# A change to a kernel

A Trainium2 kernel in raw Bass. Each change is traced through the code before it is run; then its result is given, and at the end why.

## The inputs

The reference program's inputs, by name, type and shape:

~~~text
L0_attn_a_x: float32 [1, 1024, 256]
L0_attn_a_W_in: float32 [256, 1024]
L0_attn_a_conv_w: float32 [512, 1, 3]
L0_attn_a_conv_b: float32 [512]
L0_attn_a_W_x: float32 [512, 160]
L0_attn_a_W_dt: float32 [128, 512]
L0_attn_a_b_dt: float32 [512]
L0_attn_a_A_log: float32 [512, 16]
L0_attn_a_D: float32 [512]
L0_attn_a_W_out: float32 [512, 256]
L0_attn_b_Wq: float32 [256, 2048]
L0_attn_b_bq: float32 [2048]
L0_attn_b_Wk: float32 [256, 2048]
L0_attn_b_bk: float32 [2048]
L0_attn_b_Wv: float32 [256, 2048]
L0_attn_b_bv: float32 [2048]
L0_attn_b_Wo: float32 [2048, 256]
L0_attn_b_bo: float32 [256]
L0_ffn_lut: float32 [16]
L0_ffn_gate_idx: int32 [688, 256]
L0_ffn_up_idx: int32 [688, 256]
L0_ffn_down_idx: int32 [256, 688]
~~~

## The kernel

This version passes the check below. Parts that the changes do not touch are left out, as marked.

~~~python
from contextlib import ExitStack
import numpy as np
import concourse.bass as bass
from concourse import mybir
ALU = mybir.AluOpType
ACT = mybir.ActivationFunctionType
F32 = mybir.dt.float32
F32R = mybir.dt.float32r
BF16 = mybir.dt.bfloat16
I32 = mybir.dt.int32
AX_X = mybir.AxisListType.X
P = 128
BANK = 512
SLAB = 256
EPS = 1e-5
# ... lines 16 to 18 left out
        self.nc, self.at, self.end = nc, start, end
    def tile(self, name, shape, dtype=F32):
        size = {F32: 4, F32R: 4, I32: 4, BF16: 2}[dtype]
        for n in shape[1:]:
            size *= n
        t = self.nc.alloc_sbuf_tensor_at(name, list(shape), dtype, offset=self.at)
        self.at += (size + 31) // 32 * 32
        assert self.at <= self.end, (name, self.at, self.end)
        return t
    def pair(self, name, shape):
        return self.tile(name + "_hi", shape, F32R), self.tile(name + "_lo", shape, F32R)
# ... lines 30 to 32 left out
):
    TOK, DM = x.shape
    DI = conv_b.shape[0]
    NS = A_log.shape[1]
    R = W_dt.shape[0]
    HD = Wq.shape[1]
    DH = P
    NH = HD // DH
    INTER = gate_idx_T.shape[1]
    NLUT = lut.shape[0]
    NT = TOK // P
    KD = DM // P
    CT = DI // P
    NB = TOK // BANK
    FM = (INTER + P - 1) // P
    FREM = INTER - (FM - 1) * P
    NP = NH // 2
    SCALE = float(1.0 / np.sqrt(np.float32(DH)))
    assert R == P and NT == 8 and KD == 2 and CT == 4 and NB == 2 and NS == 16 and NLUT == 16
    MW = [min(P, INTER - m * P) for m in range(FM)]
    with ExitStack() as ctx:
        sem = lambda name: ctx.enter_context(nc.semaphore(name))
        psum = ctx.enter_context(nc.psum_tensor("psum", [P, 8, BANK], F32))
        base = (nc.sbuf_base + 31) // 32 * 32
        top = nc.sbuf_usable_end // 32 * 32
# ... lines 58 to 63 left out
        half_neg = keep.tile("half_neg", [P, NT])
        ones_col = keep.tile("ones_col", [P, 1])
        stats = keep.tile("stats", [P, NT, 6])
        mean_var = keep.tile("mean_var", [P, NT, 2])
        var_eps = keep.tile("var_eps", [P, NT])
        rstd = keep.tile("rstd", [P, NT])
# ... lines 70 to 77 left out
        bq_t = keep.tile("bq_t", [P, NH])
# ... lines 79 to 81 left out
        lut_row = keep.tile("lut_row", [P, NLUT])
        lut_step = keep.tile("lut_step", [P, NLUT // 2])
        res = keep.tile("res", [P, NT, DM])
        xn_at = keep.at
        xn = keep.tile("xn", [P, NT, DM])
        xnT = keep.pair("xnT", [P, KD, TOK])
        def cursor(at, end=top):
            return SbufPlan(nc, at, end)
# ... lines 90 to 93 left out
        xc = mp.tile("xc", [P, CT, TOK])
        inner_hi_t = mp.tile("inner_hi", [P, CT, TOK], F32R)
        raws = mp.at
        inner = (inner_hi_t, mp.tile("inner_lo", [P, CT, TOK], F32R))
# ... lines 98 to 101 left out
        building = mp.at
        sz2 = mp.tile("sz2", [P, CT, TOK])
# ... lines 104 to 113 stand in the diff
        win_raw = pre.tile("win_raw", [P, KD, 2 * DI])
        win = pre.pair("win", [P, KD, 2 * DI])
        taps = [pre.tile(f"taps{i}", [P, TOK]) for i in range(2)]
        tanh_xz = [pre.tile(f"tanh_xz{i}", [P, TOK]) for i in range(2)]
        assert pre.at <= top - 4 * P
# ... lines 119 to 131 stand in the diff
        wdn = fw.pair("wdn", [P, FM, DM])
        fp = cursor(keep.at, late)
        hid = [fp.pair(f"hid{i}", [P, FM, BANK]) for i in range(2)]
        f_tanh = [fp.tile(f"f_tanh{i}", [P, BANK]) for i in range(2)]
# ... lines 136 to 168 stand in the diff
        ln_stats, ln_mv, ln_rstd, ln_xn, ln_turned, ln_hi, ln_lo = (
# ... lines 170 to 177 stand in the diff
         weighed, y_added, y_read, inner_f, inner_hi, inner_lo, op_made, res1) = (
            sem(n) for n in (
# ... lines 180 to 183 left out
        gu_made, f_tanhed, f_gated, f_mult, hid_hi, hid_lo, dn_made, f_res = (
# ... lines 185 to 194 left out
        def product(e, acc, pairs, first=True, last=True):
# ... lines 196 to 201 left out
        def cut(pair, *ix):
            return tuple(t[ix] for t in pair)
        def split_hi_pool(e, hi, src):
            return e.tensor_scalar(hi, src, 1.0, 0.0, ALU.mult, ALU.add)
        def split_lo(e, lo, src, hi):
            return e.tensor_tensor(lo, src, f32(hi), ALU.subtract)
# ... lines 208 to 233 stand in the diff
        units_at = {}
        for n in range(NH * NT):
# ... lines 236 to 238 left out
        unit_no = {u: k for k, u in enumerate(all_units)}
# ... lines 240 to 245 stand in the diff
            return max((j + 1 for j in range(k) if unit_bank(j) == unit_bank(k)), default=0)
        def groups(i):
            return [(b, min(b + 4, i + 1)) for b in range(0, i + 1, 4)]
# ... lines 249 to 259 stand in the diff
                e.dma_start(f32(wgu[i][:]), wgu_dram[i]).then_inc(ld["wffn"], 16)
                e.dma_start(f32(wdn[i][:, 0:FM - 1]), wdn_dram[i][:, 0:FM - 1]).then_inc(ld["wffn"], 16)
                e.dma_start(f32(wdn[i][0:FREM, FM - 1]), wdn_dram[i][0:FREM, FM - 1]).then_inc(ld["wffn"], 16)
        def load_wq(e, k):
            if k >= 1:
# ... lines 265 to 270 stand in the diff
                e.wait_ge(w_split, 2 * n)
            cols = slice(r * 2 * DH, (r + 1) * 2 * DH)
            src = Wo[cols, :] if name == "wo" else (Wk if name == "wk" else Wv)[:, cols]
            e.dma_start(w_raw[:], src.rearrange("(k p) n -> p k n", p=P)).then_inc(ld["w"], 16)
        @block.sync
        def _(e):
# ... lines 277 to 290 left out
            for b in range(NBUILD + 2):
                if b < NBUILD:
                    _, _, src, parts, cols = builds[b]
                    if b >= 2:
                        e.wait_ge(bits_done, 4 * (b - 1))
                    e.dma_start(idx_t[b % 2][0:parts, 0:cols], src).then_inc(ld[f"idx{b % 2}"], 16)
# ... lines 297 to 326 stand in the diff
                e.dma_start(out_t[:, i], res[:, i]).then_inc(out_stored, 16)
            e.wait_ge(out_stored, 16 * NT)
        def pe_layer_norm(e, L):
            e.wait_ge(consts_made, 2)
            for g in range(NT // 2):
# ... lines 332 to 338 left out
                mm.then_inc(ln_turned, 1)
        def pe_mamba(e):
# ... lines 341 to 353 stand in the diff
                mm.then_inc(xz_made, 1)
            e.wait_ge(mw_hi, 2)
            e.wait_ge(mw_lo, 2)
# ... lines 357 to 381 left out
            def rows(s):
                for w in range(2):
                    b = 2 * s + w
                    if b == 0:
                        e.wait_ge(relu_done, CT)
                        e.wait_ge(softp_done, CT)
                        e.wait_ge(xd_lo, 2)
                    if b >= 2:
                        e.wait_ge(row_copied, b - 1)
                    col = w * NS + s % NS
                    for n in range(NB):
                        for part in range(2):
                            mm = e.matmul(psum[:, 4 + 2 * (b % 2) + n],
                                          ident_r[0:2 * NS, col:col + 1].broadcast_to([2 * NS, P]),
                                          bct[part][:, n * BANK:(n + 1) * BANK],
                                          start=part == 0, stop=part == 1)
# ... lines 398 to 406 stand in the diff
                    if s == NS:
# ... lines 408 to 424 left out
        def pe_ffn(e, f):
            Q = 2 * FM
            def gate_up(k):
# ... lines 428 to 433 stand in the diff
                         cut(xnT, slice(None), kt, slice(n * BANK, (n + 1) * BANK))) for kt in range(KD)])
                mm.then_inc(gu_made, 1)
            def down(i):
                n = i // 4
                e.wait_ge(hid_lo, Q * f + (n + 1) * FM)
                if i >= 2:
                    e.wait_ge(f_res, NT * f + i - 1)
                mm = product(e, psum[:, 6 + i % 2, 0:DM], [
                    (cut(hid[n], slice(0, MW[m]), m, slice((i % 4) * P, (i % 4 + 1) * P)),
# ... lines 443 to 449 stand in the diff
                down(i)
# ... lines 451 to 454 left out
        def pe_attention(e):
            def unit(u):
                kind, a, b = u
                k = unit_no[u]
# ... lines 459 to 468 stand in the diff
                    mm = product(e, acc, [
# ... lines 470 to 517 left out
            def values(n):
# ... lines 519 to 525 left out
                acc = psum[:, 6, 0:SLAB]
                vh = lambda j: cut(v2[h // 2 % 2], slice(None), j, slice((h % 2) * DH, (h % 2 + 1) * DH))
# ... lines 528 to 534 stand in the diff
            scores(1)
# ... lines 536 to 555 left out
        def turn_views(g):
            src = psum[:, 6 + g % 2].rearrange("p (t k c) -> p t k c", t=2, k=KD)
            dst = [t[:, :, g * 2 * P:(g + 1) * 2 * P].rearrange("p k (t c) -> p t k c", t=2) for t in xnT]
            return src, dst
# ... lines 560 to 564 left out
        def act_mamba(e):
# ... lines 566 to 573 left out
            def tanh(m):
# ... lines 575 to 579 left out
                else:
                    e.wait_ge(xz_made, m + 1)
                    nc.scalar.activation(tanh_xz[m % 2][:], two(m), ACT.Tanh, scale=0.5).then_inc(tanh_done, 1)
            def xc_high(m):
                e.wait_ge(gated, m + 1)
# ... lines 585 to 602 stand in the diff
                    nc.scalar.activation(dtin[0][:, 0, 0:TOK], two(2 * CT), ACT.Copy).then_inc(xd_hi, 1)
                else:
                    nc.scalar.activation(bct[0][:], two(2 * CT + 1)[0:2 * NS], ACT.Copy).then_inc(xd_hi, 1)
# ... lines 606 to 610 left out
            for c in range(CT):
# ... lines 612 to 621 left out
                nc.scalar.activation(t[:], t[:], ACT.Ln, bias=ones_col[:]).then_inc(softp_done, 1)
# ... lines 623 to 639 stand in the diff
                    if j >= 2:
# ... lines 641 to 654 stand in the diff
                n, m = divmod(k, FM)
# ... lines 656 to 659 left out
                nc.scalar.activation(f_tanh[k % 2][0:w], psum[0:w, 2 * (k % 3)], ACT.Tanh,
                                     scale=0.5).then_inc(f_tanhed, 1)
# ... lines 662 to 675 left out
            def unit(u):
                kind, a, b = u
                if kind not in "KV":
                    return
                k = unit_no[u]
                e.wait_ge(unit_made, k + 1)
                acc = psum[:, unit_bank(k)]
                if kind == "K":
                    nc.scalar.activation(unit_target(u, 0), acc, ACT.Identity,
                                         bias=bk_t[:, a:a + 1]).then_inc(unit_hi, 1)
                else:
                    nc.scalar.activation(unit_target(u, 0), acc, ACT.Copy).then_inc(unit_hi, 1)
# ... lines 688 to 732 left out
        def _(e):
# ... lines 734 to 747 left out
            act_attention(e)
# ... lines 749 to 789 stand in the diff
            def conv(m):
# ... lines 791 to 798 left out
            def gate(m):
                e.wait_ge(tanh_done, m + 1)
                src = taps[m % 2][:] if m < CT else two(m)
# ... lines 802 to 813 stand in the diff
                e.wait_ge(xd_hi, m + 1)
# ... lines 815 to 830 left out
            def scan(j):
                e.wait_ge(decay_done, j + 1)
                e.wait_ge(drive_done, j + 1)
                if j >= 3:
                    e.wait_ge(y_added, j - 2)
                nc.vector.tensor_tensor_scan(state[j % 3][:], decay[j % 2][:], drive[j % 2][:], 0.0,
                                             ALU.mult, ALU.add).then_inc(scanned, 1)
# ... lines 838 to 844 stand in the diff
                y = psum[:, 2 * (c % 2):2 * (c % 2) + 2].rearrange("p a b -> p (a b)")
                e.wait_ge(drive_done, 32 * (c // 2 + 1))
                nc.vector.scalar_tensor_tensor(out=dtu[:, c], in0=xc[:, c], scalar=dskip[:, c:c + 1], in1=y,
                                               op0=ALU.mult, op1=ALU.add).then_inc(y_read, 1)
# ... lines 849 to 862 stand in the diff
        own = [0]
        def dve_ffn(e, f):
            Q = 2 * FM
# ... lines 866 to 897 left out
        def dve_attention(e):
            def unit(u):
                kind, a, b = u
                k = unit_no[u]
# ... lines 902 to 910 stand in the diff
                    if a == 0:
# ... lines 912 to 934 left out
            def turned_lo(n):
                h, i = divmod(n, NT)
                for g, (a, b) in enumerate(groups(i)):
                    t = turned_before(n) + g
                    e.wait_ge(pT_hi, t + 1)
                    dst, src = turned_views(n, t, a, b)
                    nc.vector.tensor_tensor(dst[1], src, f32(dst[0]), ALU.subtract).then_inc(pT_lo, 1)
            def value_lo(n):
                s = n // 2
                e.wait_ge(oT_hi, s + 1)
                dst, src = value_views(s)
# ... lines 946 to 955 stand in the diff
                inverse(n)
# ... lines 957 to 969 left out
        def _(e):
# ... lines 971 to 978 left out
            nc.vector.tensor_scalar(convb_half[:], convb[:], 0.5, None, ALU.mult).then_inc(small_done, 1)
            e.wait_ge(consts_made, 3)
# ... lines 981 to 988 stand in the diff
            dve_layer_norm(e, 2, lambda i: (f_res, i + 1))
            dve_attention(e)
            dve_layer_norm(e, 3, lambda i: (unit_done, unit_no[("O", NP - 1, i // 2)] + 1))
# ... lines 992 to 1002 stand in the diff
        def pool_attention(e):
            def split(name, r):
                pair = {"wk": wk, "wv": wv, "wo": wo}[name]
                e.wait_ge(ld["w"], 8 * split_no[(name, r)])
                if r >= 1:
                    last = {"wk": ("K", 2 * r - 1, NB - 1), "wv": ("V", r - 1, NT // 2 - 1),
                            "wo": ("O", r - 1, NT // 2 - 1)}[name]
                    e.wait_ge(unit_made, unit_no[last] + 1)
                split_hi_pool(nc.gpsimd, pair[0][:], w_raw[:]).then_inc(w_split, 1)
                e.wait_ge(w_split, split_no[(name, r)] - 1)
# ... lines 1013 to 1034 stand in the diff
                split_lo(nc.gpsimd, lo, src, hi).then_inc(q_split, 1)
            def norm(n):
                h, i = divmod(n, NT)
# ... lines 1038 to 1049 stand in the diff
            norm(1)
# ... lines 1051 to 1068 stand in the diff
            nc.gpsimd.memset(causal[:], 0.0).then_inc(pool_own, 1)
            nc.gpsimd.memset(half_neg[:], -0.5).then_inc(consts_made, 1)
# ... lines 1071 to 1079 left out
            for k, (w, raw) in enumerate(((wx, wx_raw[:]), (wdt, wdt_raw[:]), (wout, wout_raw[:]))):
# ... lines 1081 to 1107 stand in the diff
            e.wait_ge(dtu_done, CT)
            for s in range(2 * NS):
                e.wait_ge(row_copied, 2 * s + 1)
                for c in range(2):
# ... lines 1112 to 1126 stand in the diff
    "L0_attn_a_x", "L0_attn_a_W_in", "L0_attn_a_conv_w", "L0_attn_a_conv_b", "L0_attn_a_W_x", "L0_attn_a_W_dt",
# ... lines 1128 to 1131 left out
def kernel(**inputs):
# ... lines 1133 to 1136 left out
    for name in INPUTS:
# ... lines 1138 to 1145 left out
        args.append(nc.dram_tensor("in_" + name, list(a.shape), mybir.dt.from_np(a.dtype), kind="ExternalInput").ap())
# ... lines 1147 to 1151 left out
~~~

## The check

Each version is built for the chip and then run in the instruction-level simulator with its race detector on. The run must end, and the outputs must be finite and agree with the reference within bounds. A version can fail by a data race, a semaphore race, a deadlock, NaN or inf, wrong values, a read of memory that it has not written, or a refusal by the build. The simulator fills memory that was never written with NaN and refuses most reads of bytes that still belong to an earlier tile. The race detector takes semaphore waits and drains, with what follows from them, as order. Queue order serves between TensorE's matmuls and transposes, except in the row-tile case below; on another engine it does not order a compute instruction's write after an earlier compute instruction's read, whatever the distance. It also counts as data races, when nothing orders them, two engines on one PSUM bank and 32-partition quadrant, reads included; two matmuls from different row tiles of one tiling mode into one bank and quadrant; and two Pool instructions in which different Q7 cores both read or both write the same 16 partitions, the cores being counted from each operand's start partition. A wait on an engine's compute instruction covers its earlier compute instructions. Most reads of SBUF or PSUM bytes last written under another tensor's name are refused, padding included.

## Change 1, to the kernel above

~~~diff
--- before.py
+++ after.py
@@ -104,10 +104,11 @@
         dt = mp.tile("dt", [P, CT, TOK])
         dtu = mp.tile("dtu", [P, CT, TOK])
         bp = cursor(building, mp.at)
-        idx_t = [bp.tile(f"idx{i}", [P, INTER], I32) for i in range(2)]
-        bit0, bit1, bit2, bit3 = (bp.tile(f"bit{i}", [P, INTER], I32) for i in range(4))
-        pick = [bp.tile(f"pick{i}", [P, INTER]) for i in range(NLUT // 2)]
-        whi, wlo = bp.pair("built", [P, INTER])
+        BW = INTER // 2
+        idx_t = [bp.tile(f"idx{i}", [P, BW], I32) for i in range(2)]
+        bits = [[bp.tile(f"bit{k}_{i}", [P, BW], I32) for k in range(4)] for i in range(2)]
+        pick = [[bp.tile(f"pick{k}_{i}", [P, BW]) for k in range(NLUT // 2)] for i in range(2)]
+        built = [bp.pair(f"built{i}", [P, BW]) for i in range(2)]
         bct = mp.pair("bct", [2 * NS, TOK])
         shared = mp.at
         pre = cursor(shared)
@@ -119,13 +120,13 @@
         dtin = win
         softp = taps
         sp = cursor(shared)
-        b_row = [sp.tile(f"b_row{i}", [P, TOK]) for i in range(2)]
-        c_row = [sp.tile(f"c_row{i}", [P, TOK]) for i in range(2)]
+        xn_rows = [xn[:, i * NT // 2:(i + 1) * NT // 2].rearrange("p t c -> p (t c)") for i in range(2)]
+        b_row = [sp.tile(f"b_row{i}", [P, TOK])[:] for i in range(2)] + [xn_rows[0]]
+        c_row = [sp.tile(f"c_row{i}", [P, TOK])[:] for i in range(2)] + [xn_rows[1]]
         decay = [sp.tile(f"decay{i}", [P, TOK]) for i in range(2)]
         drive = [sp.tile(f"drive{i}", [P, TOK]) for i in range(2)]
         state = [sp.tile(f"state{i}", [P, TOK]) for i in range(3)]
-        late = top - 4 * (KD * 2 * INTER + FM * DM) * 2 - 256
-        late = min(late, top - 4 * NH * TOK // 2 - 4 * KD * BANK - 64) // 32 * 32
+        late = (top - 4 * (KD * 2 * INTER + FM * DM) * 2 - 64) // 32 * 32
         assert late >= shared
         fw = cursor(late)
         wgu = fw.pair("wgu", [P, KD, 2 * INTER])
@@ -136,33 +137,42 @@
         f_gate = [fp.tile(f"f_gate{i}", [P, BANK]) for i in range(2)]
         f_prod = [fp.tile(f"f_prod{i}", [P, BANK]) for i in range(2)]
         HALF = TOK // 2
-        lp = cursor(late)
-        qT = lp.tile("qT", [P, NH, HALF])
-        wq_raw = lp.tile("wq_raw", [P, KD, BANK])
+        HTOK = TOK // NH
+        HH = HALF // HTOK
         ap_ = cursor(keep.at, late)
         kT = [ap_.pair(f"kT{i}", [P, TOK]) for i in range(2)]
         v2 = [ap_.pair(f"v2{i}", [P, NT, 2 * DH]) for i in range(2)]
-        q = [ap_.pair(f"q{i}", [P, TOK]) for i in range(2)]
+        probs = [ap_.tile(f"probs{i}", [P, TOK]) for i in range(2)]
+        neg_max, row_sum, row_inv = (ap_.tile(n, [P, NH, NT]) for n in ("neg_max", "row_sum", "row_inv"))
+        ap_.at = max(ap_.at, fp.at)
         w_raw = ap_.tile("w_raw", [P, KD, 2 * DH])
         wk = ap_.pair("wk", [P, KD, 2 * DH])
         wv = ap_.pair("wv", [P, KD, 2 * DH])
         wo = ap_.pair("wo", [P, 2, DM])
-        probs = [ap_.tile(f"probs{i}", [P, TOK]) for i in range(2)]
+        first = ap_.at
+        q = [ap_.pair(f"q{i}", [P, TOK]) for i in range(2)]
         pT = ap_.pair("pT", [P, NT, SLAB])
+        qstage0 = cursor(first, ap_.at).tile("qstage0", [P, HH, NH, HTOK])
+        first = ap_.at
         oT = [ap_.pair(f"oT{i}", [P, 2, TOK]) for i in range(2)]
-        neg_max, row_sum, row_inv = (ap_.tile(n, [P, NH, NT]) for n in ("neg_max", "row_sum", "row_inv"))
-        wqp = cursor(xn_at, xn_at + 4 * NT * DM)
-        wq = wqp.pair("wq", [P, KD, BANK])
+        wqp = cursor(first, ap_.at)
+        wq_raw = wqp.tile("wq_raw", [P, KD, BANK])
+        wq = [wqp.pair(f"wq{i}", [P, KD, BANK]) for i in range(2)]
+        qstage = [qstage0, cursor(late).tile("qstage1", [P, HH, NH, HTOK])]
+        q_raw = [xn[:, i * NT // 2:(i + 1) * NT // 2].rearrange("p t c -> p (t c)").rearrange(
+            "p (c t) -> p c t", c=NH) for i in range(2)]
         wgu_dram = [nc.dram_tensor(f"wgu_dram{i}", [P, KD, 2 * INTER], F32, kind="Internal").ap() for i in range(2)]
         wdn_dram = [nc.dram_tensor(f"wdn_dram{i}", [P, FM, DM], F32, kind="Internal").ap() for i in range(2)]
+        q_dram = nc.dram_tensor("q_dram", [NH, P, NH * HTOK], F32, kind="Internal").ap()
         ld = {n: sem("ld_" + n) for n in (
             "x", "win", "small", "lut", "bias", "wx", "wdt", "wout", "idx0", "idx1",
-            "wffn", "w", "wq")}
+            "wffn", "w", "wq", "q")}
+        q_stored = sem("q_stored")
         consts_made = sem("consts_made")
         ones_made = sem("ones_made")
         consts_cast = sem("consts_cast")
         out_stored = sem("out_stored")
-        spilled = sem("spilled")
+        spilled = [sem(f"spilled{i}") for i in range(2)]
         dve_own = sem("dve_own")
         act_own = sem("act_own")
         pool_own = sem("pool_own")
@@ -170,8 +180,8 @@
             sem(n) for n in ("ln_stats", "ln_mv", "ln_rstd", "ln_xn", "ln_turned", "ln_hi", "ln_lo"))
         win_hi, win_lo = sem("win_hi"), sem("win_lo")
         mw_hi, mw_lo = sem("mw_hi"), sem("mw_lo")
-        bits_done, pick_filled, weight_picked, weight_hi, weight_lo = (
-            sem(n) for n in ("bits_done", "pick_filled", "weight_picked", "weight_hi", "weight_lo"))
+        bits_done, act_picks, pool_picks, weight_picked, weight_hi, weight_lo = (
+            sem(n) for n in ("bits_done", "act_picks", "pool_picks", "weight_picked", "weight_hi", "weight_lo"))
         small_done = sem("small_done")
         (xz_made, tap_mid, conv_done, tanh_done, gated, xc_hi, xc_lo, xd_made, xd_hi, xd_lo, dtp_made,
          softp_done, relu_done, dt_done, dtu_done, row_made, row_copied, decay_done, drive_done, scanned,
@@ -208,26 +218,31 @@
         builds = []
         for kt in range(KD):
             for g, src in enumerate((gate_idx_T, up_idx_T)):
-                builds.append((wgu_dram, (slice(None), kt, slice(g * INTER, (g + 1) * INTER)),
-                               src[kt * P:(kt + 1) * P, :], P, INTER))
+                for c in range(0, INTER, BW):
+                    builds.append((wgu_dram, (slice(None), kt, slice(g * INTER + c, g * INTER + c + BW)),
+                                   src[kt * P:(kt + 1) * P, c:c + BW], P, BW))
         for m in range(FM):
             builds.append((wdn_dram, (slice(0, MW[m]), m, slice(None)), down_idx_T[m * P:m * P + MW[m], :], MW[m], DM))
         NBUILD = len(builds)
+        PICKS = NLUT // 2
+        ACT_PICKS = 3
         block = ctx.enter_context(nc.Block())
+        def all_spilled(e):
+            for i in range(2):
+                e.wait_ge(spilled[i], 32 * ((NBUILD + 1 - i) // 2))
         def step_units(n):
             h, i = divmod(n, NT)
             r, st = h // 2, (h % 2) * NT + i
             units = []
-            if r >= 1 and st < NT and st % 2:
-                units.append(("O", r - 1, st // 2))
-            if i in (0, 2) and h + 1 < NH:
-                units.append(("K", h + 1, i // 2))
-            if st >= NT and st % 2 and r + 1 < NP:
-                units.append(("V", r + 1, (st - NT) // 2))
-            if h == NH // 2 - 2 and i >= NT - 4:
-                units += [("Q", 1, 4 * (i - (NT - 4)) + c) for c in range(4)]
+            if i in (0, 1) and h + 1 < NH:
+                units.append(("K", h + 1, i))
+            for t in {2: (0,), 4: (1,), 6: (2, 3)}.get(i, ()):
+                if st < NT and r >= 1:
+                    units.append(("O", r - 1, t))
+                if st >= NT and r + 1 < NP:
+                    units.append(("V", r + 1, t))
             return units
-        first_units = [("Q", 0, c) for c in range(NH)]
+        first_units = [("Q", a, c) for a in range(2) for c in range(NH)]
         first_units += [("K", 0, s) for s in range(NB)] + [("V", 0, t) for t in range(NT // 2)]
         last_units = [("O", NP - 1, t) for t in range(NT // 2)]
         all_units = list(first_units)
@@ -240,6 +255,8 @@
         hi_no = {u: k for k, u in enumerate(u for u in all_units if u[0] in "KV")}
         wq_chunk = lambda u: u[1] * 4 + u[2] // 4
         def unit_bank(k):
+            if k < 2 * NH:
+                return k % 6
             middle = len(first_units) <= k < len(all_units) - len(last_units)
             return 7 if middle else 4 + k % 4
         def bank_free(k):
@@ -249,11 +266,8 @@
         def turned_before(n):
             h, i = divmod(n, NT)
             return 12 * h + (i if i <= 4 else 4 + 2 * (i - 4))
-        split_order = [("wk", 0), ("wv", 0)]
-        for r in range(NP):
-            if r + 1 < NP:
-                split_order += [("wk", r + 1), ("wv", r + 1)]
-            split_order.append(("wo", r))
+        split_order = [("wk", 0), ("wv", 0)] + [(w, r + (w != "wo")) for r in range(NP) for w in ("wk", "wv", "wo")
+                                                if r + (w != "wo") < NP]
         split_no = {k: 2 * n + 2 for n, k in enumerate(split_order)}
         def load_ffn_weights(e):
             for i in range(2):
@@ -265,6 +279,15 @@
                 e.wait_ge(wq_split, 2 * k)
             e.dma_start(wq_raw[:], Wq[:, (k % 4) * BANK:(k % 4 + 1) * BANK].rearrange(
                 "(k p) n -> p k n", p=P)).then_inc(ld["wq"], 16)
+        def store_q(e, half):
+            e.wait_ge(unit_done, unit_no[("Q", half, NH - 1)] + 1)
+            e.dma_start(q_dram.rearrange("h p n -> p h n")[:, half * HH:(half + 1) * HH],
+                        qstage[half][:].rearrange("p h c t -> p h (c t)")).then_inc(q_stored, 16)
+        def load_q(e, h):
+            e.wait_ge(q_stored, 16 * (h // HH + 1))
+            if h >= 2:
+                e.wait_ge(q_split, 4 * (h - 1))
+            e.dma_start(q_raw[h % 2].rearrange("p c t -> p (c t)"), q_dram[h]).then_inc(ld["q"], 16)
         def load_w(e, n):
             name, r = split_order[n]
             if n >= 1:
@@ -297,30 +320,32 @@
                 if b >= 2:
                     dram, where, _, parts, cols = builds[b - 2]
                     e.wait_ge(weight_lo, b - 1)
-                    for i, t in enumerate((whi, wlo)):
-                        e.dma_start(dram[i][where], f32(t[0:parts, 0:cols])).then_inc(spilled, 16)
-            e.wait_ge(spilled, 32 * NBUILD)
+                    for i, t in enumerate(built[b % 2]):
+                        e.dma_start(dram[i][where], f32(t[0:parts, 0:cols])).then_inc(spilled[b % 2], 16)
+            all_spilled(e)
             e.wait_ge(y_added, 4 * NS)
             load_ffn_weights(e)
-            e.wait_ge(f_res, NT)
+            e.wait_ge(op_made, NT)
             load_wq(e, 0)
             load_w(e, 0)
-            for k in range(1, 4):
+            load_wq(e, 1)
+            load_w(e, 1)
+            for k in range(2, 8):
                 load_wq(e, k)
-                if k == 1:
-                    load_w(e, 1)
-            before_wq = 3 * 3 + 2
-            for n in range(2, before_wq):
+                if k == 6:
+                    store_q(e, 0)
+            load_w(e, 2)
+            load_q(e, 0)
+            load_q(e, 1)
+            store_q(e, 1)
+            load_q(e, 2)
+            for n in range(3, len(split_order)):
                 load_w(e, n)
-            load_wq(e, 4)
-            load_w(e, before_wq)
-            load_wq(e, 5)
-            load_wq(e, 6)
-            load_w(e, before_wq + 1)
-            load_wq(e, 7)
-            for n in range(before_wq + 2, len(split_order)):
-                load_w(e, n)
-            e.wait_ge(q_split, 4 * NH)
+                if n % 3 == 0 and 2 * (n // 3) + 1 < NH:
+                    load_q(e, 2 * (n // 3) + 1)
+                if n % 3 == 2 and 2 * (n // 3) + 2 < NH:
+                    load_q(e, 2 * (n // 3) + 2)
+            e.wait_ge(q_stored, 32)
             load_ffn_weights(e)
             for i in range(NT):
                 e.wait_ge(f_res, NT + i + 1)
@@ -341,13 +366,14 @@
             slot = lambda n: 2 * (n % 3)
             e.wait_ge(win_hi, 1)
             e.wait_ge(win_lo, 1)
-            e.wait_ge(ln_lo, NT // 2)
             for m in range(2 * CT):
                 if 3 <= m < 3 + CT:
                     e.wait_ge(conv_done, m - 2)
                 if m >= 3 + CT:
                     e.wait_ge(gated, m - 2)
                 for n in range(NB):
+                    if m == 0:
+                        e.wait_ge(ln_lo, 2 * n + 2)
                     mm = product(e, psum[:, slot(m) + n], [
                         (cut(win, slice(None), k, slice(m * P, (m + 1) * P)),
                          cut(xnT, slice(None), k, slice(n * BANK, (n + 1) * BANK))) for k in range(KD)])
@@ -398,9 +424,10 @@
                     mm.then_inc(row_made, 1)
             e.wait_ge(consts_cast, 3)
             rows(0)
+            rows(1)
             for s in range(2 * NS):
-                if s + 1 < 2 * NS:
-                    rows(s + 1)
+                if s + 2 < 2 * NS:
+                    rows(s + 2)
                 for c in range(2):
                     j = 2 * s + c
                     e.wait_ge(weighed, j + 1)
@@ -428,6 +455,8 @@
                 n, m = divmod(k, FM)
                 if k >= 3:
                     e.wait_ge(f_mult, Q * f + k - 2)
+                if m == 0:
+                    e.wait_ge(ln_lo, 4 * (2 * f + 1) + 2 * n + 2)
                 for g in range(2):
                     mm = product(e, psum[0:MW[m], 2 * (k % 3) + g], [
                         (cut(wgu, slice(None), kt, slice(g * INTER + m * P, g * INTER + m * P + MW[m])),
@@ -443,7 +472,6 @@
                      cut(wdn, slice(0, MW[m]), m, slice(None))) for m in range(FM)])
                 mm.then_inc(dn_made, 1)
             e.wait_ge(ld["wffn"], 96 * (f + 1))
-            e.wait_ge(ln_lo, 4 * (2 * f + 2))
             for k in range(FM + 2):
                 gate_up(k)
             for i in range(4):
@@ -459,10 +487,12 @@
                 acc = psum[:, unit_bank(k)]
                 if bank_free(k):
                     e.wait_ge(unit_done, bank_free(k))
+                if kind in "QKV":
+                    e.wait_ge(ln_lo, 8 + (2 * a + 2 if kind == "Q" else 4))
                 if kind == "Q":
                     e.wait_ge(wq_split, 2 * (wq_chunk(u) + 1))
                     mm = product(e, acc, [
-                        (cut(wq, slice(None), kt, slice((b % 4) * P, (b % 4 + 1) * P)),
+                        (cut(wq[wq_chunk(u) % 2], slice(None), kt, slice((b % 4) * P, (b % 4 + 1) * P)),
                          cut(xnT, slice(None), kt, slice(a * HALF, (a + 1) * HALF))) for kt in range(KD)])
                 elif kind == "K":
                     e.wait_ge(w_split, split_no[("wk", a // 2)])
@@ -528,7 +558,6 @@
                 product(e, acc, [(vh(j), cut(pT, slice(None), j, slice(None))) for j in range(i)], last=False)
                 mm = product(e, acc[:, P:SLAB], [(vh(i), cut(pT, slice(None), i, slice(P, SLAB)))], first=False)
                 mm.then_inc(pv_made, 1)
-            e.wait_ge(ln_lo, 12)
             for u in first_units:
                 unit(u)
             scores(0)
@@ -585,18 +614,24 @@
                 nc.scalar.activation(inner[0][:, m], xc[:, m], ACT.Copy).then_inc(xc_hi, 1)
             e.wait_ge(small_done, 2)
             e.wait_ge(ones_made, 1)
+            todo = list(range(NBUILD))
+            act_build(e, todo.pop(0))
             for m in range(CT):
                 tap(m)
                 if m >= 1:
                     tanh(m - 1)
                 if m >= 2:
                     xc_high(m - 2)
+                act_build(e, todo.pop(0))
             tanh(CT - 1)
             xc_high(CT - 2)
+            for n, b in enumerate(todo):
+                act_build(e, b)
+                if n == 0:
+                    xc_high(CT - 1)
+            weight_high(e, NBUILD - 1)
             for m in range(CT, 2 * CT):
                 tanh(m)
-                if m == CT:
-                    xc_high(CT - 1)
             for m in range(2):
                 e.wait_ge(xd_made, m + 1)
                 if m == 0:
@@ -623,17 +658,17 @@
             def row(b):
                 s, w = divmod(b, 2)
                 e.wait_ge(row_made, b + 1)
-                if s >= 2:
-                    e.wait_ge(drive_done if w == 0 else weighed, 2 * (s - 1))
-                dst = (b_row, c_row)[w][s % 2]
-                nc.scalar.activation(dst[:], psum[:, 4 + 2 * w:6 + 2 * w].rearrange("p a b -> p (a b)"),
+                if s >= 3:
+                    e.wait_ge(drive_done if w == 0 else weighed, 2 * (s - 2))
+                dst = (b_row, c_row)[w][s % 3]
+                nc.scalar.activation(dst, psum[:, 4 + 2 * w:6 + 2 * w].rearrange("p a b -> p (a b)"),
                                      ACT.Copy).then_inc(row_copied, 1)
             e.wait_ge(dt_done, CT)
             e.wait_ge(small_done, 3)
             e.wait_ge(xc_lo, CT)
             e.wait_ge(dtu_done, CT)
-            row(0)
-            row(1)
+            for b in range(4):
+                row(b)
             for s in range(2 * NS):
                 for c in range(2):
                     j, ct = 2 * s + c, 2 * (s // NS) + c
@@ -641,14 +676,34 @@
                         e.wait_ge(scanned, j - 1)
                     nc.scalar.activation(decay[j % 2][:], dt[:, ct], ACT.Exp,
                                          scale=aneg[:, ct, s % NS:s % NS + 1]).then_inc(decay_done, 1)
-                if s + 1 < 2 * NS:
-                    row(2 * s + 2)
-                    row(2 * s + 3)
+                if s + 2 < 2 * NS:
+                    row(2 * s + 4)
+                    row(2 * s + 5)
                 if s in (NS + 1, 2 * NS - 1):
                     for c in range(2):
                         ct = 2 * (s // (NS + 2)) + c
                         e.wait_ge(inner_f, ct + 1)
                         nc.scalar.activation(inner[0][:, ct], dtu[:, ct], ACT.Copy).then_inc(inner_hi, 1)
+        def act_build(e, b):
+            _, _, _, parts, cols = builds[b]
+            a = lambda t: t[0:parts, 0:cols]
+            e.wait_ge(bits_done, 4 * b + 1)
+            if b >= 2:
+                e.wait_ge(weight_picked, 7 * (b - 1))
+                e.wait_ge(weight_lo, b - 1)
+            for k in range(ACT_PICKS):
+                nc.scalar.activation(a(pick[b % 2][k]), a(bits[b % 2][0]), ACT.Identity,
+                                     bias=lut_row[0:parts, 2 * k:2 * k + 1],
+                                     scale=lut_step[0:parts, k:k + 1]).then_inc(act_picks, 1)
+            if b >= 1:
+                weight_high(e, b - 1)
+        def weight_high(e, b):
+            _, _, _, parts, cols = builds[b]
+            e.wait_ge(weight_picked, 7 * (b + 1))
+            if b >= 2:
+                e.wait_ge(spilled[b % 2], 32 * (b // 2))
+            nc.scalar.activation(built[b % 2][0][0:parts, 0:cols], pick[b % 2][0][0:parts, 0:cols],
+                                 ACT.Copy).then_inc(weight_hi, 1)
         def act_ffn(e, f):
             Q = 2 * FM
             for k in range(Q):
@@ -749,41 +804,51 @@
             act_layer_norm(e, 3)
             act_ffn(e, 1)
         def dve_layer_norm(e, L, ready):
-            for i in range(NT):
-                s, v = ready(i)
-                e.wait_ge(s, v)
-                nc.vector.bn_stats(stats[:, i], res[:, i]).then_inc(ln_stats, 1)
-                if i >= 1:
-                    e.wait_ge(ln_stats, NT * L + i)
-                    nc.vector.bn_aggr(mean_var[:, i - 1], stats[:, i - 1]).then_inc(ln_mv, 1)
-            e.wait_ge(ln_stats, NT * (L + 1))
-            nc.vector.bn_aggr(mean_var[:, NT - 1], stats[:, NT - 1]).then_inc(ln_mv, 1)
-            e.wait_ge(ln_rstd, L + 1)
-            for i in range(NT):
-                nc.vector.tensor_scalar(xn[:, i], res[:, i], mean_var[:, i, 0:1], rstd[:, i:i + 1],
-                                        ALU.subtract, ALU.mult).then_inc(ln_xn, 1)
-            for g in range(NT // 2):
-                e.wait_ge(ln_hi, 4 * L + g + 1)
-                src, dst = turn_views(g)
-                nc.vector.tensor_tensor(dst[1], src, f32(dst[0]), ALU.subtract).then_inc(ln_lo, 1)
-        def dve_build(e, b):
+            for g in range(NT // 2 + 2):
+                if g < NT // 2:
+                    for i in (2 * g, 2 * g + 1):
+                        e.wait_ge(*ready(i))
+                        nc.vector.bn_stats(stats[:, i], res[:, i]).then_inc(ln_stats, 1)
+                    for i in (2 * g, 2 * g + 1):
+                        e.wait_ge(ln_stats, NT * L + i + 1)
+                        nc.vector.bn_aggr(mean_var[:, i], stats[:, i]).then_inc(ln_mv, 1)
+                if 1 <= g <= NT // 2:
+                    e.wait_ge(ln_rstd, 4 * L + g)
+                    for i in (2 * g - 2, 2 * g - 1):
+                        nc.vector.tensor_scalar(xn[:, i], res[:, i], mean_var[:, i, 0:1], rstd[:, i:i + 1],
+                                                ALU.subtract, ALU.mult).then_inc(ln_xn, 1)
+                if g >= 2:
+                    turned_low(e, L, g - 2)
+        def turned_low(e, L, g):
+            e.wait_ge(ln_hi, 4 * L + g + 1)
+            src, dst = turn_views(g)
+            nc.vector.tensor_tensor(dst[1], src, f32(dst[0]), ALU.subtract).then_inc(ln_lo, 1)
+        def dve_bits(e, b):
             dram, where, src, parts, cols = builds[b]
             a = lambda t: t[0:parts, 0:cols]
             e.wait_ge(ld[f"idx{b % 2}"], 16 * (b // 2 + 1))
-            if b >= 1:
-                e.wait_ge(weight_picked, 7 * b)
-                e.wait_ge(pick_filled, 8 * b)
-            for k, t in enumerate((bit0, bit1, bit2, bit3)):
+            if b >= 2:
+                e.wait_ge(weight_picked, 7 * (b - 1))
+                e.wait_ge(act_picks, ACT_PICKS * (b - 1))
+                e.wait_ge(pool_picks, (PICKS - ACT_PICKS) * (b - 1))
+            for k, t in enumerate(bits[b % 2]):
                 nc.vector.tensor_single_scalar(a(t), a(idx_t[b % 2]), 1 << k, ALU.bitwise_and).then_inc(bits_done, 1)
-            e.wait_ge(pick_filled, 8 * (b + 1))
+        def dve_build(e, b):
+            if b + 1 < NBUILD:
+                dve_bits(e, b + 1)
+            dram, where, src, parts, cols = builds[b]
+            a = lambda t: t[0:parts, 0:cols]
+            pk, bt = pick[b % 2], bits[b % 2]
+            e.wait_ge(act_picks, ACT_PICKS * (b + 1))
+            e.wait_ge(pool_picks, (PICKS - ACT_PICKS) * (b + 1))
             e.wait_ge(bits_done, 4 * (b + 1))
-            for k in range(4):
-                nc.vector.copy_predicated(a(pick[2 * k]), a(bit1), a(pick[2 * k + 1])).then_inc(weight_picked, 1)
-            e.wait_ge(weight_picked, 7 * b + 4)
-            for k in range(2):
-                nc.vector.copy_predicated(a(pick[4 * k]), a(bit2), a(pick[4 * k + 2])).then_inc(weight_picked, 1)
-            e.wait_ge(weight_picked, 7 * b + 6)
-            nc.vector.copy_predicated(a(pick[0]), a(bit3), a(pick[4])).then_inc(weight_picked, 1)
+            n = 0
+            for level, step in ((1, 1), (2, 2), (3, 4)):
+                if n:
+                    e.wait_ge(weight_picked, 7 * b + n)
+                for k in range(0, PICKS, 2 * step):
+                    nc.vector.copy_predicated(a(pk[k]), a(bt[level]), a(pk[k + step])).then_inc(weight_picked, 1)
+                    n += 1
         def dve_mamba(e):
             slot = lambda n: 2 * (n % 3)
             two = lambda n: psum[:, slot(n):slot(n) + 2].rearrange("p a b -> p (a b)")
@@ -802,12 +867,17 @@
                 dst = xc[:, m] if m < CT else sz2[:, m - CT]
                 nc.vector.scalar_tensor_tensor(out=dst, in0=tanh_xz[m % 2][:], scalar=1.0, in1=src,
                                                op0=ALU.add, op1=ALU.mult).then_inc(gated, 1)
+            dve_bits(e, 0)
+            todo = list(range(NBUILD))
             for m in range(CT):
                 conv(m)
                 if m >= 1:
                     gate(m - 1)
+                dve_build(e, todo.pop(0))
             gate(CT - 1)
-            e.wait_ge(spilled, 32 * NBUILD)
+            for b in todo:
+                dve_build(e, b)
+            all_spilled(e)
             for m in range(CT, 2 * CT):
                 gate(m)
             for m in range(2):
@@ -838,7 +908,7 @@
             def weigh(j):
                 e.wait_ge(scanned, j + 1)
                 e.wait_ge(row_copied, 2 * (j // 2) + 2)
-                nc.vector.tensor_tensor(state[j % 3][:], state[j % 3][:], c_row[j // 2 % 2][:],
+                nc.vector.tensor_tensor(state[j % 3][:], state[j % 3][:], c_row[j // 2 % 3],
                                         ALU.mult).then_inc(weighed, 1)
             def finish(c):
                 e.wait_ge(y_added, 32 * (c // 2) + 31 + c % 2)
@@ -849,14 +919,14 @@
                 e.wait_ge(y_read, c + 1)
                 nc.vector.scalar_tensor_tensor(out=dtu[:, c], in0=dtu[:, c], scalar=0.5, in1=sz2[:, c],
                                                op0=ALU.mult, op1=ALU.mult).then_inc(inner_f, 1)
-            for cp in range(2):
-                for k in range(2 * NS):
-                    scan(32 * cp + k)
-                    if k >= 1:
-                        weigh(32 * cp + k - 1)
-                weigh(32 * cp + 2 * NS - 1)
-                finish(2 * cp)
-                finish(2 * cp + 1)
+            for j in range(4 * NS + 1):
+                if j < 4 * NS:
+                    scan(j)
+                if j >= 1:
+                    weigh(j - 1)
+                if j in (2 * NS + 1, 4 * NS):
+                    finish(2 * (j // (2 * NS + 2)))
+                    finish(2 * (j // (2 * NS + 2)) + 1)
             for i in range(NT):
                 e.wait_ge(op_made, i + 1)
                 nc.vector.tensor_tensor(res[:, i], res[:, i], psum[:, 4 + i % 4, 0:DM], ALU.add).then_inc(res1, 1)
@@ -902,9 +972,7 @@
                 acc = psum[:, unit_bank(k)]
                 if kind == "Q":
                     e.wait_ge(unit_made, k + 1)
-                    if a == 1:
-                        e.wait_ge(q_split, 4 * (NH // 2))
-                    nc.vector.tensor_scalar(qT[:, b], acc, bq_t[:, b:b + 1], SCALE,
+                    nc.vector.tensor_scalar(qstage[a][:, :, b], acc.rearrange("p (h t) -> p h t", t=HTOK), bq_t[:, b:b + 1], SCALE,
                                             ALU.add, ALU.mult).then_inc(unit_done, 1)
                 elif kind == "O":
                     e.wait_ge(unit_made, k + 1)
@@ -946,10 +1014,10 @@
                 nc.vector.scalar_tensor_tensor(out=dst[1], in0=src, scalar=bv_t[:, n // NT:n // NT + 1],
                                                in1=f32(dst[0]), op0=ALU.add, op1=ALU.subtract).then_inc(oT_lo, 1)
             e.wait_ge(ld["bias"], 64)
+            for u in first_units:
+                unit(u)
             for i in range(NT):
                 nc.vector.tensor_tensor(res[:, i], res[:, i], bo_row[:], ALU.add).then_inc(bo_added, 1)
-            for u in first_units:
-                unit(u)
             for n in range(2):
                 row_max(n)
             for n in range(2):
@@ -981,8 +1049,6 @@
             nc.vector.tensor_copy(ident_r[:], ident[:]).then_inc(consts_cast, 1)
             nc.vector.tensor_copy(ident_b[:], ident[:]).then_inc(consts_cast, 1)
             nc.vector.tensor_copy(causal_b[:], causal[:]).then_inc(consts_cast, 1)
-            for b in range(NBUILD):
-                dve_build(e, b)
             dve_mamba(e)
             dve_layer_norm(e, 1, lambda i: (res1, i + 1))
             dve_ffn(e, 0)
@@ -992,11 +1058,14 @@
             dve_ffn(e, 1)
         def pool_layer_norm(e, L):
             e.wait_ge(consts_made, 3)
-            e.wait_ge(ln_mv, NT * (L + 1))
-            nc.gpsimd.tensor_scalar(var_eps[:], mean_var[:, :, 1], 1.0, EPS, ALU.mult, ALU.add).then_inc(pool_own, 1)
-            pown[0] += 1
-            e.wait_ge(pool_own, pown[0])
-            nc.gpsimd.tensor_tensor(rstd[:], var_eps[:], half_neg[:], ALU.pow).then_inc(ln_rstd, 1)
+            for g in range(NT // 2):
+                two = slice(2 * g, 2 * g + 2)
+                e.wait_ge(ln_mv, NT * L + 2 * g + 2)
+                nc.gpsimd.tensor_scalar(var_eps[:, two], mean_var[:, two, 1], 1.0, EPS,
+                                        ALU.mult, ALU.add).then_inc(pool_own, 1)
+                pown[0] += 1
+                e.wait_ge(pool_own, pown[0])
+                nc.gpsimd.tensor_tensor(rstd[:, two], var_eps[:, two], half_neg[:, two], ALU.pow).then_inc(ln_rstd, 1)
         pown = [0]
         def pool_lo(e, lo, src, hi, s):
             split_lo(nc.gpsimd, lo, src, hi).then_inc(s, 1)
@@ -1013,22 +1082,19 @@
                 split_lo(nc.gpsimd, pair[1][:], w_raw[:], pair[0][:]).then_inc(w_split, 1)
             def split_wq(k):
                 e.wait_ge(ld["wq"], 16 * (k + 1))
-                if k >= 1:
-                    last = ("Q", (k - 1) // 4, 4 * ((k - 1) % 4) + 3)
-                    e.wait_ge(unit_made, unit_no[last] + 1)
-                split_hi_pool(nc.gpsimd, wq[0][:], wq_raw[:]).then_inc(wq_split, 1)
+                if k >= 2:
+                    e.wait_ge(unit_made, unit_no[("Q", (k - 2) // 4, 4 * ((k - 2) % 4) + 3)] + 1)
+                split_hi_pool(nc.gpsimd, wq[k % 2][0][:], wq_raw[:]).then_inc(wq_split, 1)
                 e.wait_ge(wq_split, 2 * k + 1)
-                split_lo(nc.gpsimd, wq[1][:], wq_raw[:], wq[0][:]).then_inc(wq_split, 1)
+                split_lo(nc.gpsimd, wq[k % 2][1][:], wq_raw[:], wq[k % 2][0][:]).then_inc(wq_split, 1)
             def q_piece(h, pc):
                 npc = TOK // SLAB
                 if h >= 2:
                     e.wait_ge(scored, NT * (h - 1))
                 tok = SLAB // NH
-                t0 = (h % (NH // 2)) * (TOK // NH) + pc * tok
-                c_last = unit_no[("Q", h // (NH // 2), NH - 1)]
                 if pc == 0:
-                    e.wait_ge(unit_done, c_last + 1)
-                src = qT[:, :, t0:t0 + tok].rearrange("p c t -> p t c")
+                    e.wait_ge(ld["q"], 16 * (h + 1))
+                src = q_raw[h % 2][:, :, pc * tok:(pc + 1) * tok].rearrange("p c t -> p t c")
                 hi, lo = (t[:, pc * SLAB:(pc + 1) * SLAB].rearrange("p (t c) -> p t c", c=NH) for t in q[h % 2])
                 split_hi_pool(nc.gpsimd, hi, src).then_inc(q_hi, 1)
                 e.wait_ge(q_hi, npc * h + pc + 1)
@@ -1038,12 +1104,13 @@
                 e.wait_ge(inv_done, n + 1)
                 pr = probs[n % 2][:, 0:(i + 1) * P]
                 nc.gpsimd.tensor_scalar(pr, pr, row_inv[:, h, i:i + 1], 0.0, ALU.mult, ALU.add).then_inc(normed, 1)
-            e.wait_ge(ln_turned, 12)
-            for k in range(4):
+            split_wq(0)
+            split("wk", 0)
+            split_wq(1)
+            split("wv", 0)
+            pool_layer_norm(e, 2)
+            for k in range(2, 8):
                 split_wq(k)
-                if k == 0:
-                    split("wk", 0)
-                    split("wv", 0)
             for pc in range(TOK // SLAB):
                 q_piece(0, pc)
             norm(0)
@@ -1051,18 +1118,16 @@
             for n in range(NH * NT):
                 h, i = divmod(n, NT)
                 r, st = h // 2, (h % 2) * NT + i
+                if n + 2 < NH * NT:
+                    norm(n + 2)
                 if i < TOK // SLAB and h + 1 < NH:
                     q_piece(h + 1, i)
-                if st == 5 and r + 1 < NP:
+                if st == 4 and r + 1 < NP:
                     split("wk", r + 1)
                 if st == 6 and r + 1 < NP:
                     split("wv", r + 1)
-                if st == 10:
+                if st == 12:
                     split("wo", r)
-                if h == NH // 2 - 2 and i >= 3 and i < 7:
-                    split_wq(4 + i - 3)
-                if n + 2 < NH * NT:
-                    norm(n + 2)
         @block.gpsimd
         def _(e):
             nc.gpsimd.memset(ident[:], 0.0).then_inc(pool_own, 1)
@@ -1081,27 +1146,30 @@
                 e.wait_ge(mw_hi, k + 1)
                 pool_lo(e, w[1][:], raw, w[0][:], mw_lo)
             e.wait_ge(small_done, 1)
-            for b in range(NBUILD):
-                dram, where, src, parts, cols = builds[b]
-                a = lambda t: t[0:parts, 0:cols]
-                e.wait_ge(bits_done, 4 * b + 1)
+            for b in range(NBUILD + 1):
+                if b < NBUILD:
+                    _, _, _, parts, cols = builds[b]
+                    a = lambda t: t[0:parts, 0:cols]
+                    e.wait_ge(bits_done, 4 * b + 1)
+                    if b >= 2:
+                        e.wait_ge(weight_picked, 7 * (b - 1))
+                        e.wait_ge(weight_lo, b - 1)
+                    for k in range(ACT_PICKS, PICKS):
+                        nc.gpsimd.tensor_scalar(a(pick[b % 2][k]), a(bits[b % 2][0]), lut_step[0:parts, k:k + 1],
+                                                lut_row[0:parts, 2 * k:2 * k + 1], ALU.mult,
+                                                ALU.add).then_inc(pool_picks, 1)
                 if b >= 1:
-                    e.wait_ge(weight_picked, 7 * b)
-                    e.wait_ge(weight_lo, b)
-                for k in range(8):
-                    nc.gpsimd.tensor_scalar(a(pick[k]), a(bit0), lut_step[0:parts, k:k + 1],
-                                            lut_row[0:parts, 2 * k:2 * k + 1], ALU.mult, ALU.add).then_inc(pick_filled, 1)
-                e.wait_ge(weight_picked, 7 * (b + 1))
-                if b >= 1:
-                    e.wait_ge(spilled, 32 * b)
-                split_hi_pool(nc.gpsimd, a(whi), a(pick[0])).then_inc(weight_hi, 1)
-                e.wait_ge(weight_hi, b + 1)
-                split_lo(nc.gpsimd, a(wlo), a(pick[0]), a(whi)).then_inc(weight_lo, 1)
-            e.wait_ge(mw_lo, 3)
-            for m in range(CT):
-                e.wait_ge(xc_hi, m + 1)
-                pool_lo(e, inner[1][:, m], xc[:, m], inner[0][:, m], xc_lo)
-            e.wait_ge(spilled, 32 * NBUILD)
+                    _, _, _, parts, cols = builds[b - 1]
+                    a = lambda t: t[0:parts, 0:cols]
+                    e.wait_ge(weight_hi, b)
+                    src = built[(b - 1) % 2]
+                    pool_lo(e, a(src[1]), a(pick[(b - 1) % 2][0]), a(src[0]), weight_lo)
+                if 3 <= b < 3 + CT:
+                    if b == 3:
+                        e.wait_ge(mw_lo, 3)
+                    e.wait_ge(xc_hi, b - 2)
+                    pool_lo(e, inner[1][:, b - 3], xc[:, b - 3], inner[0][:, b - 3], xc_lo)
+            all_spilled(e)
             for c in range(CT):
                 e.wait_ge(dt_done, c + 1)
                 nc.gpsimd.tensor_tensor(dtu[:, c], dt[:, c], xc[:, c], ALU.mult).then_inc(dtu_done, 1)
@@ -1112,15 +1180,13 @@
                     j, ct = 2 * s + c, 2 * (s // NS) + c
                     if j >= 2:
                         e.wait_ge(scanned, j - 1)
-                    nc.gpsimd.tensor_tensor(drive[j % 2][:], dtu[:, ct], b_row[s % 2][:], ALU.mult).then_inc(drive_done, 1)
+                    nc.gpsimd.tensor_tensor(drive[j % 2][:], dtu[:, ct], b_row[s % 3], ALU.mult).then_inc(drive_done, 1)
                 if s in (NS + 1, 2 * NS - 1):
                     for c in range(2):
                         ct = 2 * (s // (NS + 2)) + c
                         e.wait_ge(inner_hi, ct + 1)
                         pool_lo(e, inner[1][:, ct], dtu[:, ct], inner[0][:, ct], inner_lo)
             pool_layer_norm(e, 1)
-            pool_layer_norm(e, 2)
-            e.wait_ge(f_res, NT)
             pool_attention(e)
             pool_layer_norm(e, 3)
 INPUTS = [
~~~

### Trace

1. Hunks in order.
- Build tiles become half width (BW): `idx_t`, `bits`, `pick`, `built`; the last three also become two-deep.
- `b_row`/`c_row` gain a third slot inside `xn`. `late` moves.
- The attention plan is reordered; `wq` is two-deep; `qstage`, `q_raw` (in `xn`), `q_dram`, `ld["q"]` and `q_stored` are new; `spilled` is split by parity.
- `pick_filled` becomes `act_picks` and `pool_picks`.
- `step_units`, `first_units`, `unit_bank` and `split_order` change.
- `store_q` and `load_q` are added and the sync order changes.
- PE: finer `ln_lo` waits, `rows` two steps ahead.
- ACT: `act_build`, `weight_high`, rows mod 3. DVE: layer norm in groups, builds interleaved with the convolution, `finish` moved.
- Pool: grouped norm, build loop, reordered attention.

2. Build handshake. Each trip of `dve_build(b)` first issues `dve_bits(b+1)`. For b=1 that is bits(2): waits are `weight_picked`≥7, `act_picks`≥3, `pool_picks`≥5, `ld[idx0]`≥32. All come from build 0. ACT `act_build(2)` needs `bits_done`≥9 and `weight_lo`≥1; `weight_high(0)` ran inside `act_build(1)`, and Pool's b=1 trip makes `weight_lo` 1. The predicated tree counts 4, 6, 7, matching `7 * b + n`. `built[0]` is rewritten at b=2 after `spilled[0]`≥32, which is both stores of build 0. `all_spilled` asks 32 times the number of even and odd builds, which is correct.

3. Does the interleave with the convolution close a cycle? DVE conv(0) needs tap(0), which ACT issues after `act_build(0)`, whose bits(0) DVE issued first. ACT `act_build(1)` then needs bits(1), issued by DVE after conv(0). At m=3, `act_build(4)` needs `bits_done`≥17 from `dve_build(3)`, whose bits(4) come first and need no picks later than those of build 2. Pool trip b=6 wants `xc_hi`≥4; ACT issues `xc_high(3)` right after `act_build(5)`, before it can be blocked. No cycle.

4. ACT picks read int32 bits 0/1 with pointer scale and bias. The product is exact, so one rounding equals the Pool form. `small_done`≥2 is waited before. Fine on values.

5. Rows and `finish`. s=2 writes into `xn`; PE transposes of LN0 were already read by ACT and DVE. `row(b)` for s=3 waits `drive_done` or `weighed`≥2, which is s=0 done. DVE j=33: scan(33) waits `y_added`≥31, weigh(32), then finish(0), finish(1) wait `y_added`≥32, which PE gives from s=15. At j=64 finish(2), finish(3) follow weigh(63). ACT s=17 waits `inner_f` only after decay(34), decay(35), needing `scanned`≥34, met by scan(33). LN1's write to `xn` comes after `drive_done`≥64 and `y_added`≥64, which cover the readers of slot 2.

6. Layer norm groups. DVE g=2 does stats 4,5, then xn 2,3, then low(0). Pool increments `ln_rstd` to 4L+g+1 per group, and DVE asks 4L+g one group later. The PE transpose waits (lines 332 to 338) are left out; they are not guessed at. PE `ln_lo` thresholds: xz n=0 asks 2, n=1 asks 4; FFN f=0 asks 6 and 8; Q asks 10 and 12. Each matches 256-token groups against 512-token blocks.

7. Space, assuming FM=6, NH=16 (four 512-column chunks per half). Below `late`: `fp` is 48+12 KiB = 61440; kT+v2+probs+small is 58880, so the max is 61440. Add w_raw..wo 14336, q+pT 32768, oT 32768: 141312. With INTER 688, the weights take 34304+64, giving 175680. The old total was 138752+36928 = 175680. It fits. `qstage1` needs 32768, under 34368. wq_raw plus four wq tiles take 20480, inside oT.

8. Early loads. `load_wq(0)` and `load_w(0)` wait `op_made`≥NT; their bytes lie past `fp.at`, and mamba's readers there are finished through PE. FFN 0 does not touch them.

9. Q units use banks k%6, so 0 to 5; LN2 turns use 6 and 7. K at k=32 is bank 4. V at k=36 waits `unit_done`≥33, so DVE has read banks 0 to 3 before scores(0). No bank conflict.

10. Q layout: `qstage[a][:, :, b]` is [P,8,64], from `(h t)`; stored as `[h][p][c t]`. The old t0 was (h%8)*64+pc*16, equal to the new slice. Values agree.

11. Sync versus Pool order: `load_q(4)` follows `load_w(5)`, which needs wo0 split at st=12 of r=0; head 4 is wanted at h=3. The last ones, `load_q(14)` after n=20 and `load_q(15)` after n=21, are also in time. No deadlock.

12. Now the counting of `ld["q"]`. Sync issues:
`load_q(e, 0)`
`load_q(e, 1)`
`store_q(e, 1)`
`load_q(e, 2)`.
For h=0 and h=1 `load_q` waits only `q_stored`≥16; the `q_split` wait begins at h≥2. So loads 0 and 1 are both in flight, each adding 16 to the one semaphore. Pool's `q_piece(0, 0)` does `e.wait_ge(ld["q"], 16 * (h + 1))`, that is ≥16. Can load 1's increments meet it? Nothing makes load 1 wait for load 0 or for Pool's wait. The Trainium skill's DMA page states that two DMAs in flight on one semaphore can fill each other's count, and that completion is not FIFO per issuing engine; it asks for one semaphore per in-flight slot.

13. Is some other wait closing it? Sync never waits on `ld["q"]`. `store_q(1)` waits `unit_done`, independent of the loads. Load 2 waits `q_split`≥4, which follows the ≥16 wait only, so at h=1 the ≥32 wait can be met by loads 1 and 2 together. The same holds in pairs later. By contrast, `idx0`/`idx1` and the new `spilled[0]`/`spilled[1]` are per slot, and `ld["w"]`, `ld["wq"]` wait the previous split before the next load. `q_stored` is safe: load_q(0) waits ≥16 on sync before `store_q(1)` is issued.

14. Weighing. Builds, rows, norms, banks, space and layout close as far as the printed lines go. The one open place found is `ld["q"]`: a wait at 16 that increments of load 0 or load 1 can meet, present on every schedule in the program's ordering. The unordered read of `q_raw[0]` is its consequence, so the semaphore fault should be named first. The remaining doubt is whether the checker treats DMAs of one queue as completing in order. The forecast is a semaphore race.

Verdict before the run: it fails with a semaphore race (chance of passing: 23 in 100).

### Result

The version failed with a semaphore race.

~~~text
SemaphoreRace: Pool (I-11152) waits for semaphore $113 ld_q >= 16, which can be met by SP (I-313) (incremented it to 16) and also by SP (I-315) (incremented it to 32): on hardware the wait may pass after either.
~~~

## Trying a fix

Steps 12 and 13 name this fault: Pool's `ld_q >= 16` for head 0 can be met by SP I-313 or I-315, `load_q` 0 or 1. The repair counts each `q_raw` slot alone, as `idx0` and `idx1` do, which keeps both loads in flight.

~~~diff
--- before.py
+++ after.py
@@ -167,5 +167,5 @@
         ld = {n: sem("ld_" + n) for n in (
             "x", "win", "small", "lut", "bias", "wx", "wdt", "wout", "idx0", "idx1",
-            "wffn", "w", "wq", "q")}
+            "wffn", "w", "wq", "q0", "q1")}
         q_stored = sem("q_stored")
         consts_made = sem("consts_made")
@@ -288,5 +288,5 @@
             if h >= 2:
                 e.wait_ge(q_split, 4 * (h - 1))
-            e.dma_start(q_raw[h % 2].rearrange("p c t -> p (c t)"), q_dram[h]).then_inc(ld["q"], 16)
+            e.dma_start(q_raw[h % 2].rearrange("p c t -> p (c t)"), q_dram[h]).then_inc(ld[f"q{h % 2}"], 16)
         def load_w(e, n):
             name, r = split_order[n]
@@ -1094,5 +1094,5 @@
                 tok = SLAB // NH
                 if pc == 0:
-                    e.wait_ge(ld["q"], 16 * (h + 1))
+                    e.wait_ge(ld[f"q{h % 2}"], 16 * (h // 2 + 1))
                 src = q_raw[h % 2][:, :, pc * tok:(pc + 1) * tok].rearrange("p c t -> p t c")
                 hi, lo = (t[:, pc * SLAB:(pc + 1) * SLAB].rearrange("p (t c) -> p t c", c=NH) for t in q[h % 2])
~~~

Load h+2 waits for `q_split` 4 * (h + 1), reached only after Pool's wait for head h, so each parity semaphore has one load in flight and its count is 16 * (h // 2 + 1). No memory moves and one semaphore is added. `q_stored`, `ld["w"]` and `ld["wq"]` recount as safe. What remains is a second fault behind this one, in the reused bytes or in left-out waits; a pass is the likelier outcome. Chance of passing: 77 in 100.

The patched version passed the check.

The run confirms that the parity split clears the race and that no second fault hid behind it in the check; the patched version was not run on a chip. The patch cures the fault: each wait now counts the loads of its own slot. It adds no wait, keeps loads 0 and 1 in flight together and gives up nothing of the change but one more semaphore.

## Why change 1 failed

The Trainium skill's DMA page decides the case: DMAs in flight together on one semaphore can fill each other's count, and the page asks for one semaphore per in-flight slot. Before the change no load stood here: `q_piece` read `qT` in SBUF after a wait on `unit_done`, a count of instructions of one engine.

A chip would be exposed as well: the skill page reports stale partitions on trn2 from this pattern.

The trace in hindsight. The forecast was right, by the right cause. Step 12 decided it, and step 13 confirmed that nothing on sync or Pool separates loads 0 and 1. Two slips. Step 2 says of the waits of bits(2) that "All come from build 0", but `ld[idx0]`≥32 needs the index load of build 2, which sync issues after `bits_done`≥4; the conclusion stands. Step 5 says "finish(0), finish(1) wait `y_added`≥32". The code's `32 * (c // 2) + 31 + c % 2` gives 31 for `finish(0)` and 32 for `finish(1)`; the conclusion stands. Step 6 left the PE transpose waits open. Step 9 touched the omitted `scores`. The result answers step 14's doubt as far as it matters here: both loads were issued from SP, and the checker did not let that order clear the wait. The pass of the patched version supports the closures on builds, rows, norms and space as far as the check reaches.

To carry over. When several DMAs raise one semaphore, look at each wait for the increments that it does not count. Each must be ordered after the wait or after the increments that the wait counts. If one is ordered after neither, the count does not tell which DMA has landed. A wait for the total of all the DMAs in flight leaves none uncounted.
